# A change to a kernel

A Trainium2 kernel in Tile. Each change is traced through the code before it is run; then its result is given, and at the end why.

## The inputs

From the reference program:

~~~python
kernel_name = 'mk_xattn_seq_d1_seqx_r2_da25b8'
~~~

The reference program's inputs, by name, type and shape:

~~~text
x: float32 [4, 2048, 512]
ctx_1024: float32 [4, 77, 512]
mask_BxSxS2_bk1: bool [4, 2048, 77]
L0_xattn_wq: float32 [512, 512]
L0_xattn_wk: float32 [512, 512]
L0_xattn_wv: float32 [512, 512]
L0_xattn_wo: float32 [512, 512]
L0_xattn_gamma: float32 [512]
L0_xattn_beta: float32 [512]
~~~

## The kernel

This version passes the check below.

~~~python
import contextlib
from contextlib import ExitStack
import concourse.bass as bass
import concourse.tile as tile
from concourse import mybir
from concourse._compat import with_exitstack
F32 = mybir.dt.float32
F32R = mybir.dt.float32r
BF16 = mybir.dt.bfloat16
U8 = mybir.dt.uint8
AF = mybir.ActivationFunctionType
ALU = mybir.AluOpType
AX = mybir.AxisListType
PSUM = bass.MemoryType.PSUM
P = 128
D = 512
H = 16
HD = 32
NK = 77
TAIL_K = 19
NK2 = NK + TAIL_K
NP = H // 2
PW = 160
GH = 4
NG = H // GH
HEADS = [GH * g + j for j in range(GH) for g in range(NG)]
NC_D = D // P
BLK = 256
GRP = 2 * BLK
PLACES = []
for b in range(4):
    cuts = sorted({0, NK - TAIL_K, NK} | {k for k in range(NK) if (b * NK + k) % P == 0})
    for k0, k1 in zip(cuts, cuts[1:]):
        PLACES += [(b, k0, k1, a) for a in ((None,) if k0 < NK - TAIL_K else (0, 1))]
MASKED = -3.38e38
EPS = 1.0e-5
WARM = 9
SR = 64
NPB = 3
KSCALE = 1.0 / HD**0.5
LATE = 48
LAST = 56
ORDER = """
R1 R0 R3 E l0 l2 C2 C0 C1 C3 g5 M4.4 A0 M0.1 M12.4 A1 M1.3 A3 M8.4 K2 A2 H2 J3 p i3 g4 J1 K0 i2 S0 I2 j2 S1 T0.1
e0.1 T0.2 H0 T0.0 j3 e0.0 T1.0 T0.3 e0.2 T1.1 Q4 T1.2 e0.3 F0 T1.3 I0 e1.2 r0 n0 S2 q4 e1.0 S3 T2.3 T2.0 Q7 i5 T2.1
e1.3 F2 j5 T2.2 t0 e1.1 Q6 i4 F1 g7 r1 Y1 e2.0 F3 L1 n1 T3.2 Q5 x1 T3.1 e2.1 q6 T3.3 e3.3 j4 t1 B0 e3.2 T3.0 P0.4s
q7 x2 e2.3 q5 P0.7s S4 D0 P0.5s e3.0 S6 P0.10s T4.3 P0.0s G0 B2 e3.1 R2 T4.0 g6 P0.2s e4.3 r3 P0.8s G3 n3 P0.11s B1
e2.2 D2 P0.6s T4.1 T4.2 e4.1 G2 r2 Q8 i7 t3 x11 n2 P0.3s e4.2 P0.9s T6.0 P0.1s T6.2 e4.0 j7 x0 Q9 T6.3 Z13.s t2
e6.0 Z0.s G1 e6.3 S5 r4 P1.0s T6.1 n4 P1.7s q8 Q10 e6.2 T5.3 P1.6s T5.0 P1.10s e6.1 T5.2 P1.3s T5.1 P1.5s i6 S7 t4
P1.1s Z1.s e5.3 Q11 j6 P1.11s T7.2 P1.9s e7.2 T7.3 Z2.s q9 P1.8s r6 e7.3 D1 Q13 n6 P1.4s T7.0 P1.2s T7.1 e7.0 g9
q10 x3 e7.1 Z12.s V0 q13 g8 q11 Z11.s a0.0 r7 e5.0 t6 V1 Z10.s n7 Z7.s e5.1 b0.0 S9 N t7 a1.1 Q12 e5.2 b1.1 P3.9s
a1.0 P3.5s r5 T9.0 n5 P3.11s e9.0 Q14 b1.0 P3.3s T9.2 Z8.s e9.2 T9.1 P3.2s T9.3 P3.4s e9.3 t5 Y0 S8 P3.10s a0.1 O2
P3.7s q12 i9 T8.1 P3.0s T8.0 e9.1 P2.3s T8.3 P3.8s q14 Z9.s e8.0 O3 T8.2 P3.1s b0.1 P3.6s e8.3 +2 Z5.s r9 P2.0s n9
e8.2 S10 +3 P2.7s S11 P2.2s T10.0 e8.1 s2 P2.9s O1 j9 s3 T10.3 e10.3 r8 T10.1 v1 g10 Q15 +1 e10.1 Z4.s t9 n8 P2.6s
k2 x6 T10.2 P2.11s e10.0 V3 f2 t8 i8 T11.3 P4.11s O0 e11.3 T11.2 P2.4s j8 q15 P4.9s a3.0 T11.0 P2.8s k3 T11.1 P2.1s
a3.1 S12 w2 e10.2 M16.4 P2.5s b3.1 Q19 +0 P4.6s e11.1 r10 P4.5s T12.2 n10 P2.10s b3.0 e11.2 T12.0 P4.10s O6 s0
P4.7s i10 f3 P4.8s s1 P4.0s e11.0 q19 T12.3 S13 e12.2 t10 v0 w3 V2 P4.3s r11 x7 T13.2 a2.0 n11 e13.2 P4.1s T13.1 O7
Z6.s +6 P4.4s T12.1 a2.1 k1 b2.0 P4.2s b2.1 e12.0 Z3.s f1 t11 O4 x4 x5 e12.3 g11 s6 P5.5s e12.1 j10 T13.3 P5.0s O5
T13.0 x13 k0 P5.10s r12 +7 e13.3 f0 +4 s7 S14 e13.1 +5 V4 T14.1 e13.0 v3 w0 T14.0 P5.8s T14.3 S15 n12 a4.1 P5.6s s5
e14.0 P5.3s Q17 r13 s4 P5.1s k7 T14.2 x9 v2 P5.11s t12 e14.3 P5.2s n13 Q18 P5.9s i11 T15.2 w1 q17 k4 P5.7s b4.1 k5
j11 a4.0 Q16 q18 e14.2 t13 x8 f5 e14.1 b4.0 P6.4s O9 q16 P5.4s k6 T15.1 T15.3 f7 T15.0 e15.0 O8 +9 s9 e15.3 f4 w7
P6.6s e15.2 P6.7s S16 +8 r14 V5 T16.1 e16.1 n14 w4 T16.2 w5 T16.0 x10 e16.2 S17 s8 P6.10s P6.0s t14 Q21 v4 a5.1
P6.11s e15.1 P6.1s f6 b5.1 P6.5s T17.0 a5.0 P6.9s T16.3 Q20 e16.3 g12 r15 T17.2 P6.3s n15 b5.0 e16.0 P6.8s q21
P6.2s T17.3 O11 e17.0 x15 T17.1 x12 r16 M20.4 w6 k9 q20 t15 k8 f9 O10 i12 +11 e17.3 s11 n16 w9 e17.2 P7.10s S18 +10
P7.5s V6 T18.1 e18.1 P7.9s j12 T18.0 x14 T18.2 P7.2s a6.0 S19 s10 e18.2 P7.3s t16 P7.6s Q23 v5 e17.1 P7.8s P7.1s
T18.3 f8 P7.4s T19.0 a6.1 e18.3 P7.7s T19.3 Q22 P7.0s T19.2 e19.3 g13 r17 b6.1 n17 P7.11s b6.0 x17 k11 O13 q22
e18.0 T19.1 f11 t17 e19.2 O12 q23 P8.7s e19.0 r18 +13 w11 n18 w8 s13 k10 P8.2s i13 P8.11s S20 +12 P8.0s j13 V7
T20.1 g14 e20.1 T20.2 P8.3s T20.0 P8.9s e20.2 S21 s12 x16 P8.5s t18 Q25 v6 a7.1 P8.10s e19.1 P8.6s f10 b7.1 P8.4s
T20.3 a7.0 P8.1s T21.0 Q24 e21.0 P8.8s T21.2 x19 b7.0 e20.3 r19 T21.1 n19 T21.3 O15 e20.0 q25 M24.4 k13 r20 t19 k12
f13 O14 i14 +15 e21.3 s15 n20 q24 w13 e21.2 w10 S22 +14 P9.10s V8 T22.1 e22.1 P9.9s j14 T22.0 x18 T22.2 P9.5s a8.0
S23 s14 e22.2 P9.2s t20 P9.3s Q26 v7 P9.7s e21.1 P9.4s T22.3 f12 P9.6s T23.2 a8.1 e22.3 P9.1s b8.0 Q27 P9.8s b8.1
r21 P9.11s T23.3 n21 e23.3 P9.0s T23.0 g15 k15 O17 e22.0 t21 f15 e23.2 q26 P10.4s O16 T23.1 x21 e23.0 +17 P10.7s
q27 P10.5s s17 k14 P10.11s r22 P10.3s i15 S24 +16 n22 P10.10s V9 T24.1 e24.1 g16 T24.2 w15 T24.0 P10.6s j15 e24.2
S25 s16 P10.1s P10.9s t22 Q29 a9.1 P10.2s e23.1 v8 w12 T24.3 P10.8s T25.0 a9.0 f14 P10.0s e24.3 T25.3 Q28 x23 b9.1
r23 e24.0 b9.0 q29 n23 T25.1 e25.0 O19 T25.2 x20 k17 M28.4 k16 f17 r24 t23 i16 O18 e25.3 +19 P11.2s s19 n24 w17
e25.2 q28 w14 S26 +18 P11.10s V10 T26.1 P11.4s j16 T26.0 P11.8s a10.0 T26.2 P11.6s e26.1 S27 s18 x22 P11.7s t24 Q30
v9 e26.2 P11.5s P11.11s f16 T26.3 e25.1 g17 b10.0 P11.9s T27.2 Q31 P11.1s a10.1 T27.0 e26.3 P11.3s r25 T27.3 n25
P11.0s q30 e27.3 x25 b10.1 O21 T27.1 k19 t25 e26.0 f19 q31 P12.7s e27.2 O20 r26 w16 +21 P12.1s s21 e27.0 n26 w19 L2
P12.5s k18 S28 +20 P12.9s i17 V11 T28.1 g18 e28.1 T28.2 P12.10s j17 T28.0 P12.11s S29 s20 e28.2 P12.0s P12.6s t26
Q33 v10 P12.4s a11.1 e27.1 P12.2s f18 b11.1 P12.3s T29.0 a11.0 T28.3 Q32 e28.3 P12.8s r27 T29.2 x24 n27 b11.0 e28.0
T29.1 q33 O23 k20 T29.3 e29.0 M32.4 q32 r28 t27 k21 O22 i18 f21 +23 P13.10s e29.3 s23 x27 w18 e29.2 S30 +22 n28 w21
P13.5s V12 T30.1 e30.1 P13.9s T30.0 P13.6s T30.2 j18 a12.0 S31 x26 s22 e30.2 P13.2s T30.3 Q34 P13.3s t28 e29.1
P13.1s v11 P13.4s a12.1 T31.0 P13.7s f20 e30.3 T31.3 Q35 P13.11s T31.2 g19 e31.3 r29 P13.8s b12.1 P13.0s b12.0 n29
k23 q34 O25 T31.1 e30.0 f23 t29 e31.2 O24 +25 e31.0 P14.4s s25 x29 w20 k22 r30 q35 n30 P14.2s i19 S32 g20 +24
P14.7s V13 T32.1 e32.1 P14.10s j19 T32.2 P14.9s T32.0 e32.2 w23 S33 s24 P14.11s t30 Q37 P14.3s a13.1 v12 e31.1 x28
P14.5s T32.3 f22 b13.1 a13.0 P14.6s e32.3 T33.0 Q36 P14.1s r31 T33.2 P14.8s e32.0 q37 n31 P14.0s b13.0 x31 T33.1
e33.0 O27 T33.3 M36.4 k25 t31 k24 f25 e33.3 O26 q36 P15.1s r32 P15.6s +27 i20 w22 s27 n32 w25 e33.2 P15.10s S34 +26
e33.1 V14 x30 T34.1 j20 P15.11s T34.0 a14.0 P15.2s T34.2 e34.1 S35 P15.4s s26 P15.8s t32 Q38 v13 e34.2 P15.5s g21
f24 T34.3 a14.1 P15.0s e34.3 T35.3 P15.9s b14.0 Q39 P15.7s b14.1 e35.3 P15.3s T35.2 r33 T35.0 n33 k27 q38 e34.0 O29
T35.1 e35.2 f27 t33 e35.0 O28 q39 P16.4s r34 x33 +29 n34 k26 g22 s29 P16.11s i21 P16.7s S36 +28 w27 j21 V15 T36.1
P16.5s e36.1 T36.2 w24 T36.0 P16.1s e36.2 S37 s28 P16.6s f26 P16.10s t34 Q41 a15.1 e35.1 P16.8s T36.3 P16.0s v14
T37.1 a15.0 P16.9s e36.3 T37.0 P16.2s Q40 b15.1 x32 r35 e36.0 P16.3s b15.0 n35 T37.3 e37.0 O31 r36 q41 T37.2 k29
M40.4 k28 t35 f29 i22 O30 +31 P17.10s e37.3 s31 x35 n36 w26 q40 e37.2 w29 S38 +30 P17.5s V16 P17.9s T38.1 e38.1 j22
T38.0 x34 T38.2 P17.2s a16.0 S39 s30 e38.2 P17.3s t36 P17.6s Q42 v15 P17.8s e37.1 P17.1s f28 T38.3 P17.7s T39.0
a16.1 e38.3 P17.4s T39.3 Q43 P17.0s T39.2 g23 e39.3 r37 b16.1 n37 P17.11s b16.0 T39.1 k31 O33 q42 e38.0 f31 t37
e39.2 q43 P18.4s O32 r38 x37 +33 e39.0 n38 g24 s33 P18.7s k30 P18.6s i23 S40 P18.5s +32 P18.2s j23 V17 T40.1 e40.1
P18.1s T40.2 P18.11s T40.0 e40.2 w28 S41 s32 P18.10s t38 Q45 v16 a17.1 P18.8s e39.1 w31 f30 b17.1 P18.9s T41.0
a17.0 P18.3s T40.3 Q44 e40.3 r39 T41.2 x39 n39 b17.0 e40.0 P18.0s T41.1 q45 x36 O35 e41.0 T41.3 w30 M44.4 r40 k33
t39 k32 f33 O34 i24 +35 s35 e41.3 q44 n40 w33 e41.2 P19.10s S42 +34 P19.5s V18 T42.1 e42.1 P19.9s j24 T42.0 x38
T42.2 P19.2s a18.0 S43 s34 e42.2 P19.3s t40 P19.6s Q46 v17 e41.1 P19.8s P19.1s T42.3 f32 P19.4s T43.0 a18.1 e42.3
P19.7s T43.3 Q47 P19.0s T43.2 e43.3 g25 r41 b18.1 n41 P19.11s b18.0 x41 q46 k35 O37 T43.1 e42.0 f35 t41 e43.2 q47
P20.7s O36 r42 w32 +37 e43.0 n42 P20.1s s37 L3 k34 w35 i25 P20.5s S44 +36 P20.9s j25 V19 T44.1 e44.1 P20.10s T44.2
P20.11s T44.0 P20.4s e44.2 S45 s36 P20.6s t42 g26 Q49 v18 a19.1 P20.8s e43.1 P20.2s f34 b19.1 P20.3s T45.0 a19.0
x43 T44.3 Q48 e44.3 P20.0s r43 T45.2 x40 n43 b19.0 e44.0 w34 T45.1 q49 O39 e45.0 T45.3 M48.4 t43 k37 k36 f37 O38
r44 e45.3 +39 s39 e45.2 q48 n44 w37 P21.10s S46 i26 +38 P21.5s V20 T46.1 e46.1 P21.4s j26 T46.0 P21.9s T46.2 a20.0
x42 S47 s38 e46.2 P21.2s t44 P21.6s Q50 v19 e45.1 P21.3s P21.8s T46.3 f36 P21.1s T47.0 a20.1 e46.3 P21.7s T47.3 Q51
P21.0s T47.2 k39 g27 r45 b20.1 n45 P21.11s e47.3 b20.0 x45 q50 O41 T47.1 e46.0 f39 t45 e47.2 q51 P22.7s O40 r46
P22.6s +41 e47.0 n46 P22.11s s41 P22.9s k38 P22.1s i27 S48 +40 w36 P22.4s j27 V21 T48.1 e48.1 P22.2s T48.2 P22.5s
T48.0 e48.2 g28 S49 s40 w39 t46 Q53 P22.3s v20 a21.1 e47.1 P22.8s f38 P22.10s b21.1 T49.0 P22.0s a21.0 T48.3 x47
Q52 e48.3 r47 T49.2 n47 b21.0 x44 e48.0 T49.1 w38 q53 O43 e49.0 T49.3 M52.4 r48 k41 t47 i28 f41 O42 +43 k40 s43
e49.3 q52 n48 w41 e49.2 P23.10s S50 +42 P23.5s V22 T50.1 e50.1 P23.9s j28 T50.0 x46 s42 P23.2s a22.0 S51 T50.2
P23.3s e50.2 t48 P23.6s Q54 v21 P23.8s a22.1 P23.1s e49.1 T50.3 f40 P23.4s T51.3 P23.7s T51.2 e50.3 Q55 P23.0s
b22.0 r49 g29 T51.1 e51.3 n49 P23.11s b22.1 x49 q54 k43 O45 e50.0 f43 t49 e51.2 P24.10s r50 T51.0 O44 P24.7s q55
e51.0 n50 w40 +45 P24.1s s45 i29 P24.3s S52 P24.11s +44 k42 j29 P24.9s V23 e51.1 T52.1 P24.8s T52.2 x58 T52.0 a23.0
P24.5s f42 S53 e52.0 t50 x56 P24.0s Q58 e52.1 T52.3 g31 r51 P24.2s T53.3 n51 e52.2 x62 T53.1 x60 Q57 q58 P24.6s
e53.1 b23.0 P24.4s t51 w43 e52.3 T53.2 S54 P25.4s a23.1 T53.0 P25.1s Q59 T54.2 P25.9s e54.2 T54.1 g30 b23.1 e53.0
r52 T54.3 P25.0s n52 Q56 T54.0 w42 e54.3 s44 x55 P25.10s q57 v22 e53.2 P25.2s t52 P25.8s S55 P25.3g e53.3 P25.7s
M56.4 V24 T55.3 e54.0 T55.2 M60.4 P25.6s O47 r53 T55.0 a24.0 n53 i31 q56 P25.11s b24.0 P25.5s e54.1 q59 x59 T55.1
j31 S56 i30 t53 X49 a24.1 k44 r54 P26.0s O46 T56.2 P26.10g e55.3 P26.11s b24.1 n54 +47 x51 T56.3 e55.2 P26.9s T56.0
P26.3s O49 P26.4g +46 x48 e55.1 j30 t54 P26.1s e55.0 s47 S57 f44 s49 e56.0 V25 T56.1 r55 s46 a25.0 e56.3 T57.0 O48
n55 w44 T57.2 P26.5s e57.2 y49 P26.2s P26.7g t55 a25.1 x50 Q61 P26.6g e56.2 P26.8g b25.0 v23 P27.4s e56.1 T57.1
P27.0s T57.3 u49 P27.6s b25.1 S58 e57.3 P27.1g +48 P27.3g Q62 T58.3 P27.8g e57.0 T58.1 P27.10g P27.2g r56 T58.2
e57.1 n56 T58.0 s48 V26 k47 r57 q62 e58.2 P27.11g t56 u48 S59 e58.0 n57 Q60 T59.3 T59.2 e58.3 T59.1 z49 a26.1 y48
a26.0 X51 w49 k45 z48 P27.5s Q63 e58.1 t57 f45 e59.2 q60 P28.0s r58 P27.7s T59.0 O51 e59.1 P28.2g P27.9s b26.0 n58
q61 P28.1s b26.1 e59.3 x54 q63 w48 S60 s51 k46 P28.7g P28.6g T60.1 e59.0 O50 P28.3g T60.3 P28.10g T60.2 e60.3
P28.4g x52 T60.0 u51 P28.11s t58 e60.1 S61 P28.5s P28.9s V27 r59 T61.1 e60.2 w45 n59 T61.2 y51 a27.0 O52 a27.1 +50
e60.0 t59 e61.2 T61.3 P29.8s P29.4g X55 P29.1g +52 x53 f47 e61.3 T61.0 P28.8s S62 r60 P29.10s b27.1 X54 e61.1 T62.3
T62.2 O53 n60 w47 T62.0 e61.0 P29.11s b27.0 T62.1 P29.6s e62.1 r61 P29.2s s50 n61 O55 P29.9s t60 e62.3 x57 P29.5a
+53 P29.0g t61 e62.0 P29.7g S63 f46 V28 s53 a28.0 T63.0 T63.1 P30.0s a28.1 O54 u50 s55 P30.9a P30.8s P29.3g P30.4a
P30.11s y50 P30.5g e62.2 P30.10s T63.3 u53 P30.6s b28.0 X57 P30.3g b28.1 P30.7a P30.2s O56 r62 e63.3 y55 P30.1s n62
s52 e63.0 T63.2 s54 u52 O57 e63.1 +56 t62 e63.2 y53 V29 z50 h63.0 z53 a29.0 m63.0 h63.1 s56 V30 a29.1 U62.9s U62.4a
b29.0 w53 U62.5g U62.3a y52 U62.1s X59 a30.0 b29.1 m63.1 w50 U62.10a s57 U62.8s O58 a30.1 U62.6s b30.0 u57 U62.0a
t63 U62.7s u55 x63 u54 U62.2s b30.1 U63.1a O60 U63.0s U63.7g y57 U62.11a x61 z52 +58 w52 z51 U63.11s s58 O59 w46
U63.4s +60 u58 y54 U63.8g y58 u56 s60 X62 U63.3g z54 W62 s59 u60 w54 U63.2s c62 U63.6g O61 y60 U63.5a U63.10g y56
U63.9a u59 y59 d62 z59 O62 z60 z57 z58 +61 z56 W63 s62 w56 c63 w51 X63 s61 u62 w57 d63 O63 u61 w58 y62 z55 y61 w55
z62 z61 s63 w61 w59 u63 y63 w62 z63 w60 w63
"""
SLOTS = {
    "mm": (
        "5012367450123457602315476023715420136754323016547341561502347165342176524731065234275631027345014326"
        "0157432065105417026354701352761043526710576340215734610532746015237426031752463107412506347152063572"
        "0416352076342157063412573216054372601537614205371642605134726013540627351046723542701635420175460327"
        "1456302750341267504137524603157264037465102374516370524617302546521074365207147213051263743615702543"
        "7621530647214063736074251672406735261062345062450732450762"
    ),
    "q": "1010101010101010",
    "xth": "10101010101010101",
    "xtl": "10101010101010101",
    "xtf": "010101010101010101010101010101",
    "PT": "1010101010101010101010101010101010",
    "B": "0101011010101010101010101010101010",
    "AH": "1010010101010101010101010101010101",
    "AL": "1010010101010101010101010101010101",
    "o": "765401237654314526014536702145637021546307215463072145637025321",
    "nm": "0120102101201201201201201201201201201201201201201201201201201201",
    "sum": "0120102101201201201201201201201201201201201201201201201201201201",
    "ri": "0120120120120120120120120120120120120120120120120120120120120120",
    "st": "0120120120120120120120120120120120120120120120120120120120120120",
    "mv": "012012012012012012012012",
    "rn": "012010210210210210210210",
    "mb": "0101",
    "m8": "0000",
}
@with_exitstack
def xattn_layernorm(
    ctx: ExitStack,
    tc: tile.TileContext,
    x: bass.AP,
    xT: bass.AP,
    xT0: bass.AP,
    ctxT: bass.AP,
    mask: bass.AP,
    wq: bass.AP,
    wk: bass.AP,
    wv: bass.AP,
    wo: bass.AP,
    gamma: bass.AP,
    beta: bass.AP,
    out: bass.AP,
):
    nc = tc.nc
    NB = mask.shape[0]
    TPB = mask.shape[2]
    NT = NB * TPB
    NBLK = NT // 2
    ctx.enter_context(tc.manual_schedule())
    const = ctx.enter_context(tc.tile_pool(name="const", bufs=1))
    sb = ctx.enter_context(tc.tile_pool(name="sb", bufs=1))
    tiny = ctx.enter_context(tc.tile_pool(name="tiny", bufs=1))
    ps = ctx.enter_context(tc.tile_pool(name="ps", bufs=1, space=PSUM))
    slots = {tag: iter(places) for tag, places in SLOTS.items()}
    def buf(shape, dtype, tag, name):
        pool = tiny if shape[-1] <= H else sb
        return pool.tile(shape, dtype, tag=tag + next(slots[tag]), name=name)
    def once(held, key, shape, dtype, tag):
        if key not in held:
            held[key] = buf(shape, dtype, tag, f"{tag}_{key}")
        return held[key]
    def bank(name):
        return ps.tile([P, 512], F32, tag="mm" + next(slots["mm"]), name=name)
    const.tile([P, 96], F32, name="pad")
    wqh = const.tile([P, NC_D, D], F32R, name="wqh")
    wql = const.tile([P, NC_D, D], F32R, name="wql")
    woh = const.tile([P, NC_D, D], F32R, name="woh")
    wol = const.tile([P, NC_D, D], F32R, name="wol")
    kct = const.tile([P, NG, NB, NK2], F32, name="kct")
    vsb = const.tile([NK2, NB, 2, D // 2], F32, name="vsb")
    gam = const.tile([P, D], F32, name="gam")
    bet = const.tile([P, D], F32, name="bet")
    small = const.tile([P, 128], F32, name="small")
    ident = const.tile([P, D // 2], F32, name="ident")
    warm = ident.bitcast(BF16)
    ident = ident[:, :P]
    mhalf, mneg, gates, eps = small[:, 0:2], small[:, 2:4], small[:, 4:5], small[:, 6:8]
    pbuf = [const.tile([P, NP, PW], F32, name=f"pbuf{i}") for i in range(NPB)]
    stage_a = buf([P, 2, NC_D, D], F32, "PT", name="stage_a")
    stage_b = buf([P, 2, NC_D, D], F32, "PT", name="stage_b")
    ctx_f = buf([P, NC_D, NB * NK2], F32, "B", name="ctx_f")
    ctx_h = buf([P, NC_D, NB * NK2], F32R, "B", name="ctx_h")
    wvh = [buf([P, D], F32R, "o", name=f"wvh{c}") for c in range(NC_D)]
    wv2 = [buf([P, 2, D], F32R, t, name=f"wvl{t}") for t in ("AH", "AL")]
    wvl = [wv2[c // 2][:, c % 2] for c in range(NC_D)]
    ctx_2 = [buf([P, 2, NB * NK2], F32R, t, name=f"ctx_l{t}") for t in ("AH", "AL")]
    ctx_s = [[ctx_h[:, c, : NB * NK], ctx_2[c // 2][:, c % 2, : NB * NK]] for c in range(NC_D)]
    def wview(w, c):
        return w[c * P : (c + 1) * P, :]
    def split(hi, lo, src):
        nc.scalar.copy(hi, src)
        nc.vector.tensor_tensor(lo, src, hi.bitcast(F32), ALU.subtract)
    def keys_of(h):
        return slice(TAIL_K, NK2) if h % 2 == 0 else slice(0, NK)
    fx, xh, xl, qd, qp, pts, m8s, mbs = {}, {}, {}, {}, {}, {}, {}, {}
    scs, nmax, sums, bts, ahs, als, pas = {}, {}, {}, {}, {}, {}, {}
    od, pos, mvs, rns, vd, ris, parts = {}, {}, {}, {}, {}, {}, {}
    ends, tmps = {}, {}
    pe_words = [w for w in ORDER.split() if w[0] in "HBQSVWXO"]
    def load_xT(g, c):
        fx[g, c] = buf([P, 2, GRP], F32, "xtf", name=f"xtf_{g}_{c}")
        nc.sync.dma_start(fx[g, c], xT[g, :, c : c + 2])
    def cast_xT(g, c):
        nc.scalar.copy(once(xh, g, [P, NC_D, GRP], F32R, "xth")[:, c : c + 2], fx[g, c])
    def split_xT(g, c):
        l = once(xl, g, [P, NC_D, GRP], F32R, "xtl")
        nc.gpsimd.tensor_tensor(l[:, c : c + 2], fx.pop((g, c)), xh[g][:, c : c + 2].bitcast(F32), ALU.subtract)
    def q_rows(pq, m, g, rs):
        n = 0
        for c in range(NC_D):
            for w, r in ((wqh, xh), (wqh, xl), (wql, xh)):
                nc.tensor.matmul(pq, w[:, c, m * P : (m + 1) * P], r[g][:, c, rs], start=(n == 0), stop=(n == 11))
                n += 1
    def q_visit(g, m):
        pq = qp[g, m] = bank(f"pq_{g}_{m}")
        if g:
            q_rows(pq, m, g, slice(0, GRP))
        else:
            for i in range(2):
                q_rows(pq[:, i * BLK : (i + 1) * BLK], m + i, 0, slice(BLK, GRP))
    def q_evac(g, m):
        pq = qp.pop((g, m))
        if g:
            nc.vector.tensor_copy(once(qd, g, [P, NG, GRP], F32, "q")[:, m, :], pq)
        else:
            nc.vector.tensor_copy(qd[0][:, m : m + 2, BLK:], pq.rearrange("p (m r) -> p m r", m=2))
    def keys_part(pks, m, cs):
        for c in cs:
            n = 0
            for w, i in ((woh, 0), (woh, 1), (wol, 0)):
                nc.tensor.matmul(
                    pks[m][:, : NB * NK],
                    w[:, c, m * P : (m + 1) * P],
                    ctx_s[c][i],
                    start=(c == 0 and n == 0),
                    stop=(c == NC_D - 1 and n == 2),
                )
                n += 1
    def keys_evac(m, eng):
        pk = pks[m][:, : NB * NK].rearrange("p (b k) -> p b k", b=NB)
        for dst, src in ((kct[:, m, :, TAIL_K:], pk), (kct[:, m, :, :TAIL_K], pk[:, :, NK - TAIL_K :])):
            if eng is nc.scalar:
                eng.activation(dst, src, AF.Copy, scale=KSCALE)
            else:
                eng.tensor_scalar(dst, src, KSCALE, None, ALU.mult)
    def value_zeros():
        for a, z0 in ((0, 64), (1, 32), (1, 64)):
            nc.gpsimd.memset(vsb[z0 : z0 + 32, :, a], 0.0)
    def values(g):
        pv = vd[g] = bank(f"pv_{g}")
        rows = slice(g * P, min(g * P + P, NB * NK))
        n = 0
        for c in range(NC_D):
            for i, v in ((0, wvh), (0, wvl), (1, wvh)):
                nc.tensor.matmul(pv[: rows.stop - rows.start], ctx_s[c][i][:, rows], v[c], start=(n == 0), stop=(n == 11))
                n += 1
    def values_evac(g, eng):
        rows = min(P, NB * NK - g * P)
        vr = vd[g, 1] = buf([P, D], F32, "o", name=f"v_{g}")
        if eng is nc.scalar:
            eng.copy(vr[:rows], vd.pop(g)[:rows])
        else:
            eng.tensor_copy(vr[:rows], vd.pop(g)[:rows])
    def place(n, queue):
        b, k0, k1, cols = PLACES[n]
        g, r0 = divmod(b * NK + k0, P)
        src = vd[g, 1][r0 : r0 + k1 - k0].rearrange("p (a d) -> p a d", a=2)
        a = slice(0, 2) if cols is None else slice(cols, cols + 1)
        z0 = k0 + TAIL_K if cols == 1 else k0
        queue.dma_start(vsb[z0 : z0 + k1 - k0, b, a], src[:, a])
    def load_wv(c):
        nc.sync.dma_start(stage_b[:, 0, c], wview(wv, c))
    def cast_wv(c):
        nc.gpsimd.dma_start(wvh[c], wview(wv, c))
    def gate():
        nc.gpsimd.tensor_copy(gates, stage_a[:, 1, NC_D - 1, D - 1 :])
    def split_wv(c):
        nc.vector.tensor_tensor(wvl[c], stage_b[:, 0, c], wvh[c].bitcast(F32), ALU.subtract)
    def load_wo(c):
        nc.sync.dma_start(stage_b[:, 1, c], wview(wo, c))
    def cast_wo():
        nc.gpsimd.dma_start(woh, wo.rearrange("(c p) e -> p c e", p=P))
    def load_affine(i):
        nc.sync.dma_start((gam, bet)[i], (gamma, beta)[i].to_broadcast((P, D)))
    def split_wo(c):
        nc.vector.tensor_tensor(wol[:, c], stage_b[:, 1, c], woh[:, c].bitcast(F32), ALU.subtract)
    def idents():
        nc.gpsimd.memset(ident, 0.0)
        nc.gpsimd.affine_select(ident, ident, [[-1, P]], ALU.not_equal, 1.0, base=0, channel_multiplier=1)
    def load_mask(b):
        m8s[b] = buf([P, TPB, NK2], U8, "m8", f"m8_{b}")
        nc.sync.dma_start(m8s[b], mask[b])
    def mask_bias(t, n):
        b, t0 = divmod(t, TPB)
        ts = slice(t0, t0 + n)
        mb = once(mbs, b, [P, TPB, NK2], BF16, "mb")
        nc.vector.tensor_scalar(mb[:, ts], m8s[b][:, ts], MASKED, None, ALU.mult)
    def early_waits(mm, t):
        after = pe_words[pe_words.index(f"S{t}") + 1]
        for part in parts[int(after[1:])] if after[0] == "V" else ():
            info = mybir.DependencyInfo(mybir.DependencyClass.Sync, mybir.DependencyReason.DATA)
            tc.add_manual_dep(mm.ins, part.ins.name, info, reason="values' product waits ahead of the scores")
    def scores(t):
        qs, first = qd[t // 4], True
        rs = slice((t % 4) * P, (t % 4) * P + P)
        sc = scs[t] = [bank(f"sc_{t}_{j}") for j in range(GH)]
        for g in range(NG):
            for r0 in range(0, P, SR):
                for j in range(GH):
                    q = slice(HD * j, HD * (j + 1))
                    mm = nc.tensor.matmul(
                        sc[j][r0 : r0 + SR, g * NK : (g + 1) * NK],
                        qs[q, g, rs.start + r0 : rs.start + r0 + SR],
                        kct[q, g, t // TPB, keys_of(j)],
                        start=True,
                        stop=True,
                    )
                    if first:
                        early_waits(mm, t)
                    first = False
    def maxima(t, lo, hi):
        pb = pbuf[t % NPB]
        mb = mbs[t // TPB]
        nm = once(nmax, t, [P, H], F32, "nm")
        for h in HEADS[lo:hi]:
            g, j = divmod(h, GH)
            nc.vector.tensor_tensor_reduce(
                pb[:, h // 2, (h % 2) * NK : (h % 2 + 1) * NK],
                scs[t][j][:, g * NK : (g + 1) * NK],
                mb[:, t % TPB, keys_of(h)],
                -1.0,
                3.0e38,
                ALU.add,
                ALU.min,
                accum_out=nm[:, h : h + 1],
            )
    def exps(t, lo, hi):
        pb = pbuf[t % NPB]
        sm = once(sums, t, [P, H], F32, "sum")
        for h in HEADS[lo:hi]:
            nc.scalar.activation(
                pb[:, h // 2, (h % 2) * NK : (h % 2 + 1) * NK],
                pb[:, h // 2, (h % 2) * NK : (h % 2 + 1) * NK],
                AF.Exp,
                bias=nmax[t][:, h : h + 1],
                scale=-1.0,
                accum_out=sm[:, h : h + 1],
            )
    def recip(t):
        nc.vector.reciprocal(once(ris, t, [P, H], F32, "ri"), sums[t])
    def normalise(t):
        pv = pbuf[t % NPB][:, :, : 2 * NK].rearrange("p q (a k) -> p q a k", a=2)
        rv = ris[t].rearrange("p (q a) -> p q a", a=2)[:, :, :, None]
        nc.gpsimd.tensor_tensor(pv, pv, rv.to_broadcast((P, NP, 2, NK)), ALU.mult)
    def half_view(ap, r):
        return ap.rearrange("p (g r a) -> p g r a", r=2, a=2)[:, :, r]
    def recip_half(t, r):
        nc.vector.reciprocal(half_view(once(ris, t, [P, H], F32, "ri"), r), half_view(sums[t], r))
    def normalise_half(t, r):
        pv = pbuf[t % NPB].rearrange("p (g r) w -> p g r w", r=2)[:, :, r, : 2 * NK]
        pv = pv.rearrange("p g (a k) -> p g a k", a=2)
        rv = half_view(ris[t], r)[:, :, :, None]
        nc.gpsimd.tensor_tensor(pv, pv, rv.to_broadcast((P, NG, 2, NK)), ALU.mult)
    def transp(t):
        b, tt = divmod(t, 2)
        bt = once(bts, b, [P, 5, 2 * NP * 32], F32, "B")
        if b < NBLK - 1:
            bt = bt.rearrange("p c (q t r) -> p c q t r", q=NP, t=2)[:, :, :, tt, :]
        else:
            bt = bt.rearrange("p c (t q r) -> p c q t r", q=NP, t=2)[:, :, :, tt, :]
        nc.vector.transpose(
            bt.rearrange("p c q r -> p q c r"),
            pbuf[t % NPB].rearrange("p q (c r) -> p q c r", c=5),
        )
    def regroup_part(b, n, queue, cols=slice(0, 2 * NP * 32)):
        pt = once(pts, b, [P, 4, 2, 2 * NP * 32], F32, "PT")
        c, i = divmod(n, 4)
        bt = bts[b][32 * i : 32 * i + 32, :, cols]
        src = bt[:, 2:3].to_broadcast((32, 2, cols.stop - cols.start)) if c == 2 else bt[:, c : c + 4 : 3]
        parts.setdefault(b, []).append(queue.dma_start(pt[32 * c : 32 * c + 32, i, :, cols], src))
    def regroup_tile(t, n, queue):
        tt = t % 2
        regroup_part(t // 2, n, queue, slice(tt * NP * 32, (tt + 1) * NP * 32))
    def av(b):
        pt = pts[b].rearrange("p i a (q t r) -> p i a q t r", q=NP, t=2)
        for i in range(2):
            pas[b, i] = bank(f"pa_{b}_{i}")
        for g in range(NG):
            for j in range(GH):
                h = g * GH + j
                nc.tensor.matmul(
                    pas[b, g // 2][HD * j : HD * (j + 1), (g % 2) * BLK : (g % 2 + 1) * BLK],
                    vsb[:, 2 * b // TPB, h % 2, HD * (h // 2) : HD * (h // 2 + 1)],
                    pt[:NK2, :, h % 2, h // 2].rearrange("p i t r -> p t i r"),
                    start=True,
                    stop=True,
                )
    def av_tile(t):
        b, tt = divmod(t, 2)
        pt = pts[b].rearrange("p i a (t q r) -> p i a t q r", q=NP, t=2)
        pas[b, tt] = bank(f"pa_{b}_{tt}")
        for g in range(NG):
            for j in range(GH):
                h = g * GH + j
                nc.tensor.matmul(
                    pas[b, tt][HD * j : HD * (j + 1), g * P : (g + 1) * P],
                    vsb[:, t // TPB, h % 2, HD * (h // 2) : HD * (h // 2 + 1)],
                    pt[:NK2, :, h % 2, tt, h // 2],
                    start=True,
                    stop=True,
                )
    def at_part(a, b, i, by_tile):
        if by_tile:
            return a[:, :, i * P : (i + 1) * P], pas[b, i].rearrange("p (m r) -> p m r", m=NG)
        return a[:, 2 * i : 2 * i + 2], pas[b, i].rearrange("p (m r) -> p m r", m=2)
    def av_hi(b, i, by_tile=False):
        nc.scalar.copy(*at_part(once(ahs, b, [P, NG, BLK], F32R, "AH"), b, i, by_tile))
    def av_lo(b, i, by_tile=False):
        l, pv = at_part(once(als, b, [P, NG, BLK], F32R, "AL"), b, i, by_tile)
        nc.vector.tensor_tensor(l, pv, at_part(ahs[b], b, i, by_tile)[0].bitcast(F32), ALU.subtract)
    def load_x(t):
        if t < LAST:
            od[t] = buf([P, D], F32, "o", name=f"o_{t}")
        else:
            od[t] = once(ends, t // 4, [P, 4, D], F32, "xth" if t < LAST + 4 else "xtl")[:, t % 4]
        nc.sync.dma_start(od[t], x[t * P : (t + 1) * P, :])
    def resid(t):
        pos[t] = bank(f"po_{t}")
        nc.tensor.matmul(pos[t], ident, od[t], start=True, stop=False)
    def o_proj(t):
        b, tt = divmod(t, 2)
        rs = slice(tt * P, tt * P + P)
        ah, al = ahs[b], als[b]
        first = t not in pos
        if first:
            pos[t] = bank(f"po_{t}")
        for c in range(NC_D):
            for n, (a, w) in enumerate(((ah, woh), (ah, wol), (al, woh))):
                nc.tensor.matmul(
                    pos[t],
                    a[:, c, rs],
                    w[:, c, :],
                    start=(first and c == 0 and n == 0),
                    stop=(c == NC_D - 1 and n == 2),
                )
    def residual(t):
        nc.vector.tensor_tensor(od[t], pos.pop(t), od[t], ALU.add)
    def hold(t):
        nc.scalar.copy(once(tmps, t // 2, [P, 2, D], F32, "xtf")[:, t % 2], pos.pop(t))
    def residual_late(t):
        nc.gpsimd.tensor_tensor(od[t], tmps[t // 2][:, t % 2], od[t], ALU.add)
    def moments(t):
        b, tt = divmod(t, 2)
        st = buf([P, 6], F32, "st", name=f"st_{t}")
        nc.vector.bn_stats(st, od[t])
        nc.vector.bn_aggr(once(mvs, b, [P, 2, 2], F32, "mv")[:, tt, :], st)
    def rsqrt(b):
        rn = rns[b] = buf([P, 2, 2], F32, "rn", name=f"rn_{b}")
        mv = mvs[b]
        nc.gpsimd.tensor_tensor(rn[:, 0, :], mv[:, :, 1], eps, ALU.add)
        nc.gpsimd.tensor_tensor(rn[:, 0, :], rn[:, 0, :], mhalf, ALU.pow)
        nc.gpsimd.tensor_tensor(rn[:, 1, :], mv[:, :, 0], rn[:, 0, :], ALU.mult)
        nc.gpsimd.tensor_tensor(rn[:, 1, :], rn[:, 1, :], mneg, ALU.mult)
    def scale(t):
        o = od[t]
        tt = t % 2
        rn = rns[t // 2]
        nc.scalar.activation(o, o, AF.Identity, bias=rn[:, 1, tt : tt + 1], scale=rn[:, 0, tt : tt + 1])
    def affine(t):
        o = od[t]
        nc.gpsimd.tensor_tensor(o, o, gam, ALU.mult)
        nc.gpsimd.tensor_tensor(o, o, bet, ALU.add)
    def store(t):
        nc.sync.dma_start(out[t * P : (t + 1) * P, :], od.pop(t))
    def moments_one(t):
        st = buf([P, 6], F32, "st", name=f"st_{t}")
        nc.vector.bn_stats(st, pos.get(t, od[t]))
        mvs[t, 1] = tiny.tile([P, 4], F32, tag="mvt", bufs=64 - LATE, name=f"mvt_{t}")
        nc.vector.bn_aggr(mvs[t, 1][:, :2], st)
    def rsqrt_one(t):
        mv = mvs[t, 1]
        nc.gpsimd.tensor_tensor(mv[:, 2:3], mv[:, 1:2], eps[:, :1], ALU.add)
        nc.gpsimd.tensor_tensor(mv[:, 2:3], mv[:, 2:3], mhalf[:, :1], ALU.pow)
    def shift_one(t):
        mv = mvs[t, 1]
        nc.gpsimd.tensor_scalar(mv[:, 3:4], mv[:, 0:1], mv[:, 2:3], -1.0, ALU.mult, ALU.mult)
    def scale_one(t):
        mv = mvs[t, 1]
        nc.scalar.activation(od[t], pos.pop(t, od[t]), AF.Identity, bias=mv[:, 3:4], scale=mv[:, 2:3])
    def centre(t):
        nc.vector.scalar_tensor_tensor(od[t], pos.pop(t, od[t]), mvs[t, 1][:, 0:1], gam, ALU.subtract, ALU.mult)
    def finish(t):
        nc.vector.scalar_tensor_tensor(od[t], od[t], mvs[t, 1][:, 2:3], bet, ALU.mult, ALU.add)
    nc.vector.memset(warm, 0.0)
    nc.gpsimd.memset(mhalf, -0.5)
    nc.gpsimd.memset(mneg, -1.0)
    nc.gpsimd.memset(eps, EPS)
    for pb in pbuf:
        nc.gpsimd.memset(pb[:, :, 2 * NK :], 0.0)
    pw = bank("pw")
    for i in range(WARM):
        nc.tensor.matmul(pw, warm[:, :P], warm, start=True, stop=True)
    for c in range(0, NC_D, 2):
        fx[0, c] = buf([P, 2, GRP], F32, "xtf", name=f"xtf_0_{c}")
    xh[0] = buf([P, NC_D, GRP], F32R, "xth", name="xth_0")
    xl[0] = buf([P, NC_D, GRP], F32R, "xtl", name="xtl_0")
    qd[0] = buf([P, NG, GRP], F32, "q", name="q_0")
    x0h, x0l = xh[0][:, :, :BLK], xl[0][:, :, :BLK]
    f0 = {c: fx[0, c].rearrange("p c r -> p (c r)").rearrange("p (h c r) -> p h c r", h=2, c=2) for c in (0, 2)}
    for c in range(0, NC_D, 2):
        nc.sync.dma_start(f0[c][:, 0], xT0[0, :, c : c + 2])
        nc.sync.dma_start(stage_a[:, 0, c], wview(wq, c))
        nc.sync.dma_start(stage_a[:, 0, c + 1], wview(wq, c + 1))
    for c in range(0, NC_D, 2):
        nc.sync.dma_start(ctx_f[:, c : c + 2, : NB * NK], ctxT[:, c : c + 2])
    for c in range(NC_D):
        nc.sync.dma_start(stage_a[:, 1, c], wview(wk, c))
    load_mask(0)
    for c in range(0, NC_D, 2):
        nc.sync.dma_start(f0[c][:, 1], xT0[1, :, c : c + 2])
    value_zeros()
    pq0 = [bank(f"pq_0_{m}") for m in range(NG)]
    for c in range(NC_D):
        split(x0h[:, c], x0l[:, c], f0[c // 2 * 2][:, 0, c % 2])
        split(wqh[:, c], wql[:, c], stage_a[:, 0, c])
        for m in range(NG):
            for n, (w, r) in enumerate(((wqh, x0h), (wqh, x0l), (wql, x0h))):
                nc.tensor.matmul(
                    pq0[m][:, :BLK],
                    w[:, c, m * P : (m + 1) * P],
                    r[:, c, :],
                    start=(c == 0 and n == 0),
                    stop=(c == NC_D - 1 and n == 2),
                )
    for c in range(NC_D):
        split(ctx_s[c][0], ctx_s[c][1], ctx_f[:, c, : NB * NK])
        split(woh[:, c], wol[:, c], stage_a[:, 1, c])
    for m in range(0, NG, 2):
        nc.scalar.copy(qd[0][:, m, :BLK], pq0[m][:, :BLK])
        nc.vector.tensor_copy(qd[0][:, m + 1, :BLK], pq0[m + 1][:, :BLK])
    pks = [bank(f"pk_{m}") for m in range(NG)]
    for c in range(NC_D):
        for m in range(NG):
            keys_part(pks, m, (c,))
    for c in range(0, NC_D, 2):
        split(xh[0][:, c : c + 2, BLK:], xl[0][:, c : c + 2, BLK:], f0[c][:, 1])
    for c in range(0, NC_D, 2):
        fx[1, c] = stage_a[:, 0, c : c + 2]
    q4, by = H // 4, {"s": nc.sync, "a": nc.scalar, "g": nc.gpsimd}
    ops = {
        "H": lambda k, part: q_visit(0, k), "I": lambda k, part: q_evac(0, k),
        "K": lambda k, part: keys_evac(k, nc.scalar), "J": lambda k, part: keys_evac(k, nc.vector),
        "E": lambda k, part: gate(), "A": lambda k, part: load_wv(k), "C": lambda k, part: cast_wv(k),
        "F": lambda k, part: split_wv(k), "B": lambda k, part: values(k), "D": lambda k, part: values_evac(k, nc.vector),
        "o": lambda k, part: values_evac(k, nc.scalar),
        "R": lambda k, part: load_wo(k), "p": lambda k, part: cast_wo(), "G": lambda k, part: split_wo(k),
        "Y": lambda k, part: load_affine(k), "N": lambda k, part: idents(),
        "L": lambda k, part: load_mask(k), "M": mask_bias,
        "l": lambda k, part: nc.sync.dma_start(fx[1, k], xT[1, :, k : k + 2]),
        "g": lambda k, part: load_xT(k // 2, k % 2 * 2),
        "i": lambda k, part: cast_xT(k // 2, k % 2 * 2), "j": lambda k, part: split_xT(k // 2, k % 2 * 2),
        "Q": lambda k, part: q_visit(*divmod(k, 4)), "q": lambda k, part: q_evac(*divmod(k, 4)),
        "S": lambda k, part: scores(k), "T": lambda k, part: maxima(k, q4 * part, q4 * part + q4),
        "e": lambda k, part: exps(k, q4 * part, q4 * part + q4), "r": lambda k, part: recip(k),
        "n": lambda k, part: normalise(k), "h": recip_half, "m": normalise_half, "t": lambda k, part: transp(k),
        "V": lambda k, part: av(k), "W": lambda k, part: av_tile(k), "a": av_hi, "b": av_lo,
        "c": lambda k, part: av_hi(k // 2, k % 2, True), "d": lambda k, part: av_lo(k // 2, k % 2, True),
        "x": lambda k, part: load_x(k), "X": lambda k, part: resid(k), "O": lambda k, part: o_proj(k),
        "+": lambda k, part: residual(k), "s": lambda k, part: (moments_one if k >= LATE else moments)(k),
        "v": lambda k, part: rsqrt(k), "k": lambda k, part: scale(k), "f": lambda k, part: affine(k),
        "u": lambda k, part: rsqrt_one(k), "y": lambda k, part: centre(k), "z": lambda k, part: finish(k),
        "w": lambda k, part: store(k), "*": lambda k, part: hold(k), "#": lambda k, part: residual_late(k),
        "@": lambda k, part: (rsqrt_one(k), shift_one(k)), "%": lambda k, part: scale_one(k),
    }
    for word in ORDER.split():
        op, (k, part) = word[0], (word[1:] + ".").split(".")[:2]
        if op in "PU":
            (regroup_part if op == "P" else regroup_tile)(int(k), int(part[:-1]), by[part[-1]])
        elif op == "Z":
            place(int(k), by[part])
        else:
            ops[op](int(k or 0), int(part or 0))
def kernel(
    x,
    ctx_1024,
    mask_BxSxS2_bk1,
    L0_xattn_wq,
    L0_xattn_wk,
    L0_xattn_wv,
    L0_xattn_wo,
    L0_xattn_gamma,
    L0_xattn_beta,
):
    import numpy as np
    import concourse.bacc as bacc
    from concourse.bass_utils import run_bass_kernel_spmd
    x = np.asarray(x)
    c = np.asarray(ctx_1024)
    mk = np.asarray(mask_BxSxS2_bk1)
    B, S, Dm = x.shape
    NKc = c.shape[1]
    N = B * S
    xf = np.ascontiguousarray(x.reshape(N, Dm))
    arrays = {
        "x": xf,
        "xT": np.ascontiguousarray(xf.reshape(N // GRP, GRP, Dm // P, P).transpose(0, 3, 2, 1)),
        "xT0": np.ascontiguousarray(xf[:GRP].reshape(2, BLK, Dm // P, P).transpose(0, 3, 2, 1)),
        "ctxT": np.ascontiguousarray(c.reshape(B * NK, Dm // P, P).transpose(2, 1, 0)),
        "mask": np.ascontiguousarray(
            np.concatenate([mk[..., NK - TAIL_K :], mk], 2).reshape(B, S // P, P, NK2).transpose(0, 2, 1, 3)
        ),
        "wq": np.ascontiguousarray(L0_xattn_wq),
        "wk": np.ascontiguousarray(L0_xattn_wk),
        "wv": np.ascontiguousarray(np.asarray(L0_xattn_wv).reshape(Dm, NP, 2, HD).transpose(0, 2, 1, 3).reshape(Dm, Dm)),
        "wo": np.ascontiguousarray(L0_xattn_wo),
        "gamma": np.ascontiguousarray(L0_xattn_gamma).reshape(1, Dm),
        "beta": np.ascontiguousarray(L0_xattn_beta).reshape(1, Dm),
    }
    nc = bacc.Bacc("TRN2", target_bir_lowering=False, num_devices=1, dynamic_dma_scratch_size=8192)
    args = [
        nc.dram_tensor(n, a.shape, mybir.dt.from_np(a.dtype), kind="ExternalInput").ap() for n, a in arrays.items()
    ]
    o = nc.dram_tensor("out", (N, Dm), F32, kind="ExternalOutput").ap()
    with tile.TileContext(nc, schedule_with_timeline_sim=True) as tc:
        xattn_layernorm(tc, *args, o)
    r = run_bass_kernel_spmd(nc, [arrays], core_ids=[0])
    return r.results[0]["out"].reshape(B, S, Dm)
~~~

## The check

Each version is built for the chip and then run in the instruction-level simulator with its race detector on. The run must end, and the outputs must be finite and agree with the reference within bounds. A version can fail by a data race, a semaphore race, a deadlock, NaN or inf, wrong values, a read of memory that it has not written, or a refusal by the build. The simulator fills memory that was never written with NaN and refuses most reads of bytes that still belong to an earlier tile. Tile gives a tile its slot at its first write; tiles of one tag take their slots in the order in which the code first writes them, while other ready work may be reordered; a deadlock over slots is found when the kernel is built. The race detector takes semaphore waits and drains, with what follows from them, as order. Queue order serves between TensorE's matmuls and transposes, except in the row-tile case below; on another engine it does not order a compute instruction's write after an earlier compute instruction's read, whatever the distance. It also counts as data races, when nothing orders them, two engines on one PSUM bank and 32-partition quadrant, reads included; two matmuls from different row tiles of one tiling mode into one bank and quadrant; and two Pool instructions in which different Q7 cores both read or both write the same 16 partitions, the cores being counted from each operand's start partition. A wait on an engine's compute instruction covers its earlier compute instructions. Most reads of SBUF or PSUM bytes last written under another tensor's name are refused, padding included.

## Change 1, to the kernel above

~~~diff
--- before.py
+++ after.py
@@ -161,6 +161,32 @@
     "mb": "0101",
     "m8": "0000",
 }
+class RowPairs:
+    def __init__(self, nc, tc):
+        self.nc, self.tc, self.last = nc, tc, {}
+    def chunk(self, outs, terms, first, last):
+        n, hr = len(outs), P // 2
+        if first:
+            self.last = {}
+        for k in range(n):
+            for i in range(len(terms[0])):
+                for half in range(2):
+                    m = (k + half * n // 2) % n
+                    w, r = terms[m][i]
+                    rows = slice(half * hr, half * hr + hr)
+                    leads = half == m // (n // 2)
+                    mm = self.nc.tensor.matmul(
+                        outs[m],
+                        w[rows],
+                        r[rows],
+                        start=first and i == 0 and leads,
+                        stop=last and i == len(terms[0]) - 1 and not leads,
+                    )
+                    other = self.last.get((m, 1 - half))
+                    if i == 0 and other is not None:
+                        info = mybir.DependencyInfo(mybir.DependencyClass.Sync, mybir.DependencyReason.DATA)
+                        self.tc.add_manual_dep(mm.ins, other.ins.name, info, reason="the halves of the array take turns on a bank")
+                    self.last[m, half] = mm
 @with_exitstack
 def xattn_layernorm(
     ctx: ExitStack,
@@ -261,18 +287,6 @@
             nc.vector.tensor_copy(once(qd, g, [P, NG, GRP], F32, "q")[:, m, :], pq)
         else:
             nc.vector.tensor_copy(qd[0][:, m : m + 2, BLK:], pq.rearrange("p (m r) -> p m r", m=2))
-    def keys_part(pks, m, cs):
-        for c in cs:
-            n = 0
-            for w, i in ((woh, 0), (woh, 1), (wol, 0)):
-                nc.tensor.matmul(
-                    pks[m][:, : NB * NK],
-                    w[:, c, m * P : (m + 1) * P],
-                    ctx_s[c][i],
-                    start=(c == 0 and n == 0),
-                    stop=(c == NC_D - 1 and n == 2),
-                )
-                n += 1
     def keys_evac(m, eng):
         pk = pks[m][:, : NB * NK].rearrange("p (b k) -> p b k", b=NB)
         for dst, src in ((kct[:, m, :, TAIL_K:], pk), (kct[:, m, :, :TAIL_K], pk[:, :, NK - TAIL_K :])):
@@ -557,18 +571,16 @@
         nc.sync.dma_start(f0[c][:, 1], xT0[1, :, c : c + 2])
     value_zeros()
     pq0 = [bank(f"pq_0_{m}") for m in range(NG)]
+    row_pairs = RowPairs(nc, tc)
     for c in range(NC_D):
         split(x0h[:, c], x0l[:, c], f0[c // 2 * 2][:, 0, c % 2])
         split(wqh[:, c], wql[:, c], stage_a[:, 0, c])
-        for m in range(NG):
-            for n, (w, r) in enumerate(((wqh, x0h), (wqh, x0l), (wql, x0h))):
-                nc.tensor.matmul(
-                    pq0[m][:, :BLK],
-                    w[:, c, m * P : (m + 1) * P],
-                    r[:, c, :],
-                    start=(c == 0 and n == 0),
-                    stop=(c == NC_D - 1 and n == 2),
-                )
+        row_pairs.chunk(
+            [pq[:, :BLK] for pq in pq0],
+            [[(w[:, c, m * P : (m + 1) * P], r[:, c, :]) for w, r in ((wqh, x0h), (wqh, x0l), (wql, x0h))] for m in range(NG)],
+            c == 0,
+            c == NC_D - 1,
+        )
     for c in range(NC_D):
         split(ctx_s[c][0], ctx_s[c][1], ctx_f[:, c, : NB * NK])
         split(woh[:, c], wol[:, c], stage_a[:, 1, c])
@@ -577,8 +589,13 @@
         nc.vector.tensor_copy(qd[0][:, m + 1, :BLK], pq0[m + 1][:, :BLK])
     pks = [bank(f"pk_{m}") for m in range(NG)]
     for c in range(NC_D):
-        for m in range(NG):
-            keys_part(pks, m, (c,))
+        terms = ((woh, 0), (woh, 1), (wol, 0))
+        row_pairs.chunk(
+            [pk[:, : NB * NK] for pk in pks],
+            [[(w[:, c, m * P : (m + 1) * P], ctx_s[c][i]) for w, i in terms] for m in range(NG)],
+            c == 0,
+            c == NC_D - 1,
+        )
     for c in range(0, NC_D, 2):
         split(xh[0][:, c : c + 2, BLK:], xl[0][:, c : c + 2, BLK:], f0[c][:, 1])
     for c in range(0, NC_D, 2):
~~~

### Trace

1. The diff in order.
- New class `RowPairs`. `chunk` emits TensorE matmuls of 64 contraction rows, with `start`/`stop` chosen by `leads` and manual Sync edges between halves.
- `keys_part` is removed.
- In the first-queries loop, 12 full-array matmuls per chunk become 24 half-array ones into `pq0[0..3]`, 256 columns each.
- In the keys loop the same happens for `pks[0..3]`, 308 columns each.
- No tile, tag or SLOTS string changes.

2. Names. `keys_part` was called only in the loop that is replaced; the `ops` table has `"K": keys_evac` and `"J": keys_evac`, neither of which calls it. `P` and `mybir` are module names defined above the class. The comprehensions shadow only `w`, `r`, `i`, `m`, `pq`, `pk` locally. Nothing is left dangling.

3. Banks. The `mm` string begins 5 0123 6745 01. `pw` gets bank 5, `pq0` gets 0,1,2,3, `pks` gets 6,7,4,5, and the next visitors take 0 and 1. The four `outs` of each call lie in four different banks. 308 fp32 values are 1232 bytes, inside one 2 KiB bank.

4. Loop by hand, n = 4, `m = (k + half * n // 2) % n`; `half * n // 2` is 0 or 2.
- k=0: half 0 → m=0, half 1 → m=2.
- k=1: half 0 → m=1, half 1 → m=3.
- k=2: half 0 → m=2, half 1 → m=0.
- k=3: half 0 → m=3, half 1 → m=1.
Each (m, half) pair occurs once per chunk with i = 0,1,2, so all 128 rows of all three products reach every output. Four chunks give 24 matmuls per output, replacing 12 full ones.

5. Could `start` fall on the wrong matmul? `leads = half == m // 2`: m=0,1 lead with half 0, m=2,3 with half 1. These are exactly the visits at k=0 and k=1. In chunk 0 the i=0 matmul there carries `start=True`, and it is the first into its bank. The trailing half at k=2,3 has `leads` False, so it does not clear the bits and adds to the leading sum. The Trainium skill's PSUM page says that a start clears the whole bank over the quadrants written, and that a matmul without it adds where the bit is set. The leader writes all 128 output partitions and the same columns, so every bit is set. Each bank gets one start per group.

6. `stop`: `last and i == 2 and not leads`, so chunk 3, k=2 or 3. For m=0 that is half 1, for m=2 half 0. Each is the final matmul into its bank. The group closes correctly.

7. Could the two row tiles meet on one bank? At a given k, half 0 and half 1 are on banks two apart: 0/2, 1/3, 2/0, 3/1. Across k:
- chunk 0, k=0, i=0: `last` is empty, no edge, and no earlier half has touched the bank.
- chunk 0, k=2, half 0, m=2: `other = last[(2, 1)]`, the k=0, i=2 matmul of half 1, its last into bank 2. Edge added.
- chunk 0, k=2, half 1, m=0: `other = last[(0, 0)]`, k=0, i=2. Edge added.
- k=3, m=3 and m=1: edges to k=1, i=2.
- chunk 1, k=0, half 0, m=0: `other = last[(0, 1)]`, chunk 0, k=2, i=2. Edge added. Middle chunk 2 and last chunk 3 repeat this.

8. Is i=0 alone enough? i=1 and i=2 follow i=0 on the same row tile, and that i=0 has waited for the other half's last. The other half next enters the bank only with its own i=0, which waits for this half's i=2. Same-tile matmuls keep queue order. So every crossing has an edge.

9. Does the edge produce a real wait? It has class `DependencyClass.Sync`, with arguments in the order used by `early_waits`: the waiting instruction first, the awaited name second. There the awaited side is a DMA; here both ends are TensorE. Tile's automatic same-bank edge between two TensorE instructions is queue order only, on this same pair. Whether the manual Sync edge overrides it is builder behaviour outside the printed lines. Read as written, the class asks for a semaphore wait. This stays the main uncertainty.

10. `self.last = {}` on the keys' first chunk drops the query entries. Keys use banks 6,7,4,5 and queries 0 to 3, so no crossing is lost there. Bank 5 held `pw`, written by nine full-array matmuls with no reader. pk_3 enters it with a 64-row tile. The waits inside the query chunks are on TensorE instructions after `pw`, and a wait covers earlier ones, so `pw` is complete and ordered. The pair is also not of one tiling mode.

11. Could the waits deadlock? Every awaited matmul is earlier in program order on the same queue, and manual scheduling keeps that order. No cycle exists. Matmuls complete in program order by the skill's TensorE page, so counts on the semaphore rise in one order.

12. Operands. `w[rows]` and `r[rows]` slice the partition dimension of 2-D views to 0:64 and 64:128, giving stationary [64,128] and moving [64,256] or [64,308]. Both start at the same partition, 0 or 64, both legal row positions; output starts at 0 with 128 columns of the array. F32R stays on both sides. `scores` already uses shorter row tiles, though in F32; no stated rule forbids F32R on a 64-row tile.

13. Writers before reads. Per chunk `split(x0h...)` and `split(wqh...)` write all 128 partitions before the chunk's matmuls. For keys, both `split` calls for every c stand earlier. The upper half therefore reads written bytes under the same names.

14. Readers of the results. `nc.scalar.copy(qd[0][:, m, :BLK], pq0[m]...)` waits for the final write to its bank. For bank 0 that is chunk 3, k=2, half 1; the half-0 writes are earlier and covered. Trailing matmuls at k=3 touch banks 3 and 1, not 0 and 2. `keys_evac` behaves likewise. The later `cast_wo` DMA over `woh` waits for its last TensorE reader, which covers both halves.

15. Values: the same products are summed in fp32 in another order, a rounding-level change.

16. Weighing. No certain fault emerges. The riskiest new access is the trailing half entering a bank that the other row tile has just written; `if i == 0 and other is not None` with the Sync edge closes it. If that edge were dropped for a same-engine pair, the first failure would be a PSUM data race. The forecast is a pass.

Verdict before the run: it passes the check (chance of passing: 77 in 100).

### Result

The version failed with a data race.

~~~text
PsumBankConflict: PSUM bank conflict (core 0): PE WRITE(pq_0_2_138) and the earlier PE WRITE(pq_0_2_138) both use PSUM bank 3, partitions 0-31, and nothing orders them: the earlier instruction is PE instruction #24 and engine PE is only synchronized with PE instructions through #0. PSUM collision: two Tensor Engine matmuls from different row tiles (stationary operands at SBUF partitions 64 and 0, tiling mode 64x128) write the same PSUM bank quadrant (partitions 0-127 and 0-127) without ordering. The PE array runs different row tiles of one tiling mode concurrently; on trn2 this is NRT error 1004 (PSUM_COLLISION) at 4 or more fp32 columns per matmul and silently wrong sums at 1-2 columns.
Prior Instruction I-149 :  PE Matmult out=[dt.float32@pq_0_2_138_set:[[512, 128], [1, 256]]] in=[dt.float32r@xth_0_114_set+131072:[[2048, 64], [1, 256]], dt.float32r@wql_71_set+131328:[[2048, 64], [1, 128]]] start_tensor_calc=False stop_tensor_calc=False tile_size=(64, 128) tile_position=(64, 0) 
Current Instruction I-156 :  PE Matmult out=[dt.float32@pq_0_2_138_set:[[512, 128], [1, 256]]] in=[dt.float32r@xth_0_114_set:[[2048, 64], [1, 256]], dt.float32r@wqh_70_set+256:[[2048, 64], [1, 128]]] start_tensor_calc=False stop_tensor_calc=False tile_size=(64, 128) tile_position=(0, 0) 
~~~

## Trying a fix

Step 9 left this open: its manual Sync edge gave no wait. The message's pair is I-149 (k=0, i=2, half 1, m=2) and I-156 (k=2, i=0, half 0, m=2), both on `pq_0_2` in bank 3, exactly the pair of step 7's edge, yet PE is synchronized only through #0. `add_manual_dep` between the halves is the faulty line, and the keys' call has it too. Giving each half its own bank needs no TensorE wait on TensorE; the evacuation adds the halves.

~~~diff
--- before.py
+++ after.py
@@ -138,5 +138,6 @@
 SLOTS = {
     "mm": (
-        "5012367450123457602315476023715420136754323016547341561502347165342176524731065234275631027345014326"
+        "50125674367451203"
+        "0123457602315476023715420136754323016547341561502347165342176524731065234275631027345014326"
         "0157432065105417026354701352761043526710576340215734610532746015237426031752463107412506347152063572"
         "0416352076342157063412573216054372601537614205371642605134726013540627351046723542701635420175460327"
@@ -164,9 +165,7 @@
 class RowPairs:
     def __init__(self, nc, tc):
-        self.nc, self.tc, self.last = nc, tc, {}
+        self.nc, self.tc = nc, tc
     def chunk(self, outs, terms, first, last):
-        n, hr = len(outs), P // 2
-        if first:
-            self.last = {}
+        n, hr = len(outs[0]), P // 2
         for k in range(n):
             for i in range(len(terms[0])):
@@ -175,17 +174,11 @@
                     w, r = terms[m][i]
                     rows = slice(half * hr, half * hr + hr)
-                    leads = half == m // (n // 2)
-                    mm = self.nc.tensor.matmul(
-                        outs[m],
+                    self.nc.tensor.matmul(
+                        outs[half][m],
                         w[rows],
                         r[rows],
-                        start=first and i == 0 and leads,
-                        stop=last and i == len(terms[0]) - 1 and not leads,
+                        start=first and i == 0,
+                        stop=last and i == len(terms[0]) - 1,
                     )
-                    other = self.last.get((m, 1 - half))
-                    if i == 0 and other is not None:
-                        info = mybir.DependencyInfo(mybir.DependencyClass.Sync, mybir.DependencyReason.DATA)
-                        self.tc.add_manual_dep(mm.ins, other.ins.name, info, reason="the halves of the array take turns on a bank")
-                    self.last[m, half] = mm
 @with_exitstack
 def xattn_layernorm(
@@ -289,10 +282,12 @@
             nc.vector.tensor_copy(qd[0][:, m : m + 2, BLK:], pq.rearrange("p (m r) -> p m r", m=2))
     def keys_evac(m, eng):
-        pk = pks[m][:, : NB * NK].rearrange("p (b k) -> p b k", b=NB)
-        for dst, src in ((kct[:, m, :, TAIL_K:], pk), (kct[:, m, :, :TAIL_K], pk[:, :, NK - TAIL_K :])):
+        pk, pl = [half[m][:, : NB * NK].rearrange("p (b k) -> p b k", b=NB) for half in pks]
+        for dst, ks in ((kct[:, m, :, TAIL_K:], slice(0, NK)), (kct[:, m, :, :TAIL_K], slice(NK - TAIL_K, NK))):
+            src = pk[:, :, ks]
             if eng is nc.scalar:
                 eng.activation(dst, src, AF.Copy, scale=KSCALE)
             else:
                 eng.tensor_scalar(dst, src, KSCALE, None, ALU.mult)
+            nc.vector.scalar_tensor_tensor(dst, pl[:, :, ks], KSCALE, dst, ALU.mult, ALU.add)
     def value_zeros():
         for a, z0 in ((0, 64), (1, 32), (1, 64)):
@@ -571,5 +566,5 @@
         nc.sync.dma_start(f0[c][:, 1], xT0[1, :, c : c + 2])
     value_zeros()
-    pq0 = [bank(f"pq_0_{m}") for m in range(NG)]
+    pq0 = [[bank(f"pq0_{half}_{m}") for m in range(NG)] for half in range(2)]
     row_pairs = RowPairs(nc, tc)
     for c in range(NC_D):
@@ -577,5 +572,5 @@
         split(wqh[:, c], wql[:, c], stage_a[:, 0, c])
         row_pairs.chunk(
-            [pq[:, :BLK] for pq in pq0],
+            [[pq[:, :BLK] for pq in half] for half in pq0],
             [[(w[:, c, m * P : (m + 1) * P], r[:, c, :]) for w, r in ((wqh, x0h), (wqh, x0l), (wql, x0h))] for m in range(NG)],
             c == 0,
@@ -585,12 +580,12 @@
         split(ctx_s[c][0], ctx_s[c][1], ctx_f[:, c, : NB * NK])
         split(woh[:, c], wol[:, c], stage_a[:, 1, c])
-    for m in range(0, NG, 2):
-        nc.scalar.copy(qd[0][:, m, :BLK], pq0[m][:, :BLK])
-        nc.vector.tensor_copy(qd[0][:, m + 1, :BLK], pq0[m + 1][:, :BLK])
-    pks = [bank(f"pk_{m}") for m in range(NG)]
+    for m in range(NG):
+        nc.scalar.copy(qd[0][:, m, :BLK], pq0[0][m][:, :BLK])
+        nc.vector.tensor_tensor(qd[0][:, m, :BLK], pq0[1][m][:, :BLK], qd[0][:, m, :BLK], ALU.add)
+    pks = [[bank(f"pk_{half}_{m}") for m in range(NG)] for half in range(2)]
     for c in range(NC_D):
         terms = ((woh, 0), (woh, 1), (wol, 0))
         row_pairs.chunk(
-            [pk[:, : NB * NK] for pk in pks],
+            [[pk[:, : NB * NK] for pk in half] for half in pks],
             [[(w[:, c, m * P : (m + 1) * P], ctx_s[c][i]) for w, i in terms] for m in range(NG)],
             c == 0,
~~~

Each half keeps its own bank, so row tiles meet on one bank only after an evacuation by ScalarE or VectorE. Queries and keys each fill all eight banks. `H2` takes bank 0, which `K2` frees before it; `S0` follows all key evacuations. Every VectorE add reads one PSUM input. Remaining risks are `pw` before a row tile in bank 5, the immediate scalar of `scalar_tensor_tensor`, and slot order. A pass is likelier than a failure. Chance of passing: 82 in 100.

The patched version passed the check.

The run confirms that separate banks per half pass, with the immediate scalar accepted; it was not run on a chip. This cures the fault. Queries and keys each take all eight banks, so the keys' first products wait for query evacuations, an overlap given up, and extra VectorE adds appear. "`H2` takes bank 0" names tag `mm0`; the message puts `pq_0_2`, tag `mm2`, in bank 3. `scores` needs no mending.

## Why change 1 failed

The deciding rule comes from the check: queue order serves between TensorE's matmuls and transposes, except for two matmuls from different row tiles of one tiling mode into one bank and quadrant. The Trainium skill's PSUM page states the same hazard for two row tiles of one mode. Before the change full 128-row matmuls protected both loops, with queue order enough. Why the builder made no wait is not shown.

Harm on a chip from this pair is unclear: the hazard is real, but the skill's TensorE page reports in-order starts and ends, and three later matmuls of half 1 stand between the two, so overlap looks unlikely. Not run.

The trace in hindsight. Step 9 went wrong. It saw that automatic edges between two TensorE instructions are queue order only, then let "Read as written, the class asks for a semaphore wait" carry the verdict, and step 16 relied on it. The only printed precedent, `early_waits`, makes TensorE wait on a DMA, so it proves nothing for an edge from TensorE to TensorE. That the design rested wholly on this edge was visible before the run.

Step 8 counted edges correctly, but an edge is not a wait. Step 10's claim that waits inside the query chunks cover `pw` fell with them; its other ground, a different tiling mode, remains, and the patched version, which puts a row tile on the tag of `pw` with the queries, passed. Step 3 took tag digits for physical banks. That slip does not change which tiles share a bank.

To carry over. When different row tiles of one tiling mode write the same PSUM bank and quadrant, as the halves of a split contraction do here, look for a real completion wait at each change of row tile; a manual Sync edge between two TensorE instructions did not supply one here. Separate banks per row tile, as in `scores`, need no such wait.
